# A change to a kernel

A Trainium2 kernel in raw Bass. Each change is traced through the code before it is run; then its result is given, and at the end why.

## The inputs

From the reference program:

~~~python
kernel_name = 'mk_xattn_ffn_d4_seqx_r4_557b29'
~~~

The reference program's inputs, by name, type and shape:

~~~text
x: float32 [4, 512, 256]
ctx_1024: float32 [4, 512, 256]
mask_BxSxS2_ff0: float32 [4, 512, 512]
L0_xattn_Wq: float32 [256, 256]
L0_xattn_Wk: float32 [256, 256]
L0_xattn_Wv: float32 [256, 256]
L0_xattn_Wo: float32 [256, 256]
L0_ffn_attention_mask: float32 [4, 1, 1024, 1024]
L0_ffn_position_ids: int32 [4, 1024]
L0_ffn_router_w: float32 [256, 1]
L0_ffn_router_b: float32 [1]
L0_ffn_wq: float32 [256, 256]
L0_ffn_wk: float32 [256, 256]
L0_ffn_wv: float32 [256, 256]
L0_ffn_wo: float32 [256, 256]
L0_ffn_w1: float32 [256, 1024]
L0_ffn_w2: float32 [1024, 256]
L0_ffn_ln1: float32 [256]
L0_ffn_ln2: float32 [256]
L1_ffn_clip_x: float32 [1]
L1_ffn_clip_down: float32 [1]
L1_ffn_w_gate: float32 [704, 256]
L1_ffn_w_up: float32 [704, 256]
L1_ffn_w_down: float32 [256, 704]
L2_xattn_Wq: float32 [256, 256]
L2_xattn_bq: float32 [256]
L2_xattn_Wk: float32 [256, 256]
L2_xattn_bk: float32 [256]
L2_xattn_Wv: float32 [256, 256]
L2_xattn_bv: float32 [256]
L2_xattn_Wo: float32 [256, 256]
L2_xattn_bo: float32 [256]
L2_ffn_w_router: float32 [8, 256]
L2_ffn_w1_stack: float32 [8, 256, 256]
L2_ffn_w2_stack: float32 [8, 256, 256]
L2_ffn_ws1: float32 [512, 256]
L2_ffn_ws2: float32 [256, 512]
L3_xattn_ln_g: float32 [256]
L3_xattn_ln_b: float32 [256]
L3_xattn_cln_g: float32 [256]
L3_xattn_cln_b: float32 [256]
L3_xattn_Wq: float32 [256, 1024]
L3_xattn_Wkv: float32 [256, 128]
L3_xattn_Wout: float32 [1024, 256]
L3_xattn_W1: float32 [256, 2048]
L3_xattn_W2: float32 [1024, 256]
L3_ffn_gate_w: float32 [8, 256]
L3_ffn_w1: float32 [8, 256, 704]
L3_ffn_w2: float32 [8, 704, 256]
L3_ffn_w3: float32 [8, 256, 704]
~~~

## The kernel

This version passes the check below. Parts that the changes do not touch are left out, as marked.

~~~python
from contextlib import ExitStack
import concourse.bass as bass
from concourse import mybir
ALU = mybir.AluOpType
ACT = mybir.ActivationFunctionType
AX = mybir.AxisListType.X
F32 = mybir.dt.float32
F16 = mybir.dt.float16
BF16 = mybir.dt.bfloat16
I32 = mybir.dt.int32
P = 128
B = 4
S = 512
D = 256
TT = S // P
DC = D // P
NEG = -3.0e38
ROUND = 12582912.0
# ... lines 19 to 32 stand in the diff
    def __init__(self, eng, sem, base=0):
        self.eng, self.sem, self.base, self.n = eng, sem, base, 0
    def __call__(self, ins):
        self.n += 1
        ins.then_inc(self.sem, 1)
        self.eng.wait_ge(self.sem, self.base + self.n)
# ... lines 39 to 41 left out
        self.sem, self.names, self.next = sem, names, 0
# ... lines 43 to 46 left out
    def wait(self, eng, name, it=0):
# ... lines 48 to 50 left out
    def __init__(self, st, tag="", eps=1e-5):
        self.st, self.nc, self.core, self.eps = st, st.nc, st.core, eps
# ... lines 53 to 83 left out
        self.nc, self.dram = nc, dram
# ... lines 85 to 87 left out
        self.ps = ctx.enter_context(nc.psum_tensor("ps", [P, 8, S], F32))
def load_stage(core):
    nc = core.nc
    with Stage(core, "load") as st:
# ... lines 92 to 98 left out
        def _(pool):
# ... lines 100 to 102 left out
            nc.gpsimd.affine_select(out=core.ident[:], in_=core.ident[:], compare_op=ALU.not_equal, fill=1.0,
                                    base=0, pattern=[[-1, P]], channel_multiplier=1).then_inc(made, 1)
# ... lines 105 to 112 left out
def transpose_tokens(nc, core, src, bank, c, inc):
    for j in range(TT):
        last = nc.tensor.transpose(core.ps[:, bank, j * P:(j + 1) * P], src[:, j, c * P:(c + 1) * P], core.ident[:])
    last.then_inc(inc, 1)
def sigmoid_attention_stage(core):
    nc, dram = core.nc, core.dram
# ... lines 119 to 138 stand in the diff
        @block.sync
        def _(sp):
# ... lines 141 to 146 stand in the diff
        @block.gpsimd
        def _(pool):
            with pool.Fori(0, B) as b:
                norm.pool(pool, b)
        @block.tensor
# ... lines 152 to 158 stand in the diff
                def claim():
                    n = ring[0]
# ... lines 161 to 166 stand in the diff
                        last = nc.tensor.matmul(core.ps[:, bank, :], w[:, c, g * P:(g + 1) * P], rhs[:, c, :],
                                                start=(c == 0), stop=(c == DC - 1))
                    last.then_inc(ring_full, 1)
                pe.wait_ge(ctx_in, b * 16 + 16)
                for g in range(HG):
                    project(wk, g, ctxT)
                for j in range(TT):
                    bank = claim()
                    for c in range(DC):
                        last = nc.tensor.matmul(core.ps[:, bank, :], ctxT[:, c, j * P:(j + 1) * P], wv[:, c, :],
                                                start=(c == 0), stop=(c == DC - 1))
                    last.then_inc(ring_full, 1)
# ... lines 179 to 212 stand in the diff
                        last = nc.tensor.matmul(core.ps[:, bank, 0:D], oT[:, g, j * P:(j + 1) * P], wo[:, g, :],
# ... lines 214 to 250 stand in the diff
    HALF = 64
    T2 = 2
    H, HD = 16, 16
    HG, STRIP = 4, 32
    F = 1024
    FT = F // P
    NA = D + 2
    with Stage(core, "l0f") as st:
# ... lines 259 to 267 left out
        base = st.sb("slot_base", [B, 1])
# ... lines 269 to 289 left out
        qT, kT = (st.sb(n, [P, HG, T2 * P]) for n in ("qT", "kT"))
        prob = st.sb("prob", [P, H, P])
# ... lines 292 to 294 left out
        oT = st.sb("oT", [P, DC, T2 * P])
# ... lines 296 to 298 left out
        small_in, weights_in, mask_in = st.sem("small_in"), st.sem("weights_in"), st.sem("mask_in")
# ... lines 300 to 315 left out
        def _(sp):
            sp.dma_start(rw[:], dram["l0f_rw"].to_broadcast([P, D])).then_inc(small_in, 16)
            sp.dma_start(rb[:], dram["l0f_rb"].to_broadcast([P, 1])).then_inc(small_in, 16)
            sp.dma_start(freq[:], dram["rope_freq"].to_broadcast([P, HD // 2])).then_inc(small_in, 16)
            sp.dma_start(pos[:], dram["pos"]).then_inc(small_in, 16)
            sp.dma_start(base[:], dram["slot_base"]).then_inc(small_in, 16)
            sp.dma_start(ln1[:], dram["l0f_ln1"]).then_inc(small_in, 16)
            sp.dma_start(ln2[:], dram["l0f_ln2"]).then_inc(small_in, 16)
            for dst, name in ((wq, "l0f_wq"), (wk, "l0f_wk"), (wv, "l0f_wv"), (wo, "l0f_wo"), (w1, "l0f_w1"), (w2, "l0f_w2")):
                sp.dma_start(dst[:], dram[name].rearrange("(c p) n -> p c n", p=P)).then_inc(weights_in, 16)
# ... lines 326 to 351 left out
        def _(pe):
            ident = core.ident
            ps = core.ps
            pe.sem_inc(mask_used, 1)
# ... lines 356 to 375 left out
            with pe.Fori(0, B) as b:
# ... lines 377 to 384 left out
                pe.sem_inc(mask_used, 1)
# ... lines 386 to 399 left out
            pe.wait_ge(weights_in, 16 * 6)
# ... lines 401 to 417 left out
            for t in range(T2):
                ve_s.wait(pe, "kT")
                if t:
                    ve_s.wait(pe, "o0")
                for r in range(4):
                    for g in range(HG):
                        last = nc.tensor.matmul(ps[:, 2 + r, g * P:(g + 1) * P],
                                                qT[r * STRIP:(r + 1) * STRIP, g, t * P:(t + 1) * P],
                                                kT[r * STRIP:(r + 1) * STRIP, g, t * P:(t + 1) * P], start=True, stop=True,
                                                tile_position=(r * STRIP, 0))
                pe_s.done(last, f"scores{t}")
                ve_s.wait(pe, f"probs{t}")
# ... lines 430 to 441 left out
            ve_s.wait(pe, "oT")
# ... lines 443 to 470 left out
        def _(dve):
            ps = core.ps
            V = nc.vector
            dve.sem_inc(half_free, 1)
# ... lines 475 to 565 left out
            for bank, dst, name in ((3, q, "q"), (4, k, "k")):
                pe_s.wait(dve, name)
                for t in range(T2):
                    src = ps[:, bank, t * D:(t + 1) * D].rearrange("p (h d) -> p h d", h=H)
# ... lines 570 to 609 left out
            pe_s.wait(dve, "oT")
            ve_s.done(V.tensor_copy(oT[:], ps[:, 7, :].rearrange("p (c s) -> p c s", c=DC)), "oT")
# ... lines 612 to 627 left out
def causal_attention_stage(core):
    nc, dram = core.nc, core.dram
    SCALE = D ** -0.5
    with Stage(core, "l1x") as st:
        norm = Norm(st)
        xn = st.sb("xn", [P, TT, D])
        xnT = st.sb("xnT", [P, DC, S])
        ctx = st.sb("ctx", [P, 2, TT, D])
        ctxT = st.sb("ctxT", [P, 2, DC, S])
        future = st.sb("future", [P, P])
        prob = st.sb("prob", [P, TT, S])
# ... lines 639 to 650 left out
        def _(sp):
            with sp.Fori(0, B // 2) as pair:
                for i in range(2):
                    sp.wait_ge(row_used, pair * 2 + i + 1)
                    sp.dma_start(ctx[:, i, :, :], dram["ctx"][pair * 2 + i].rearrange("(j p) d -> p j d", p=P)).then_inc(ctx_in[i], 16)
                    sp.dma_start(ctxT[:, i, :, :], dram["ctxT"][pair * 2 + i].rearrange("(c p) s -> p c s", p=P)).then_inc(ctx_in[i], 16)
        @block.gpsimd
        def _(pool):
            nc.gpsimd.memset(future[:], 0.0).then_inc(zeroed, 1)
            pool.wait_ge(zeroed, 1)
            nc.gpsimd.affine_select(out=future[:], in_=future[:], compare_op=ALU.is_ge, fill=NEG,
                                    base=0, pattern=[[-1, P]], channel_multiplier=1).then_inc(future_made, 1)
# ... lines 663 to 665 left out
        def _(pe):
            ps = core.ps
            pe.sem_inc(row_used, 2)
            with pe.Fori(0, B // 2) as pair:
                for i in range(2):
# ... lines 671 to 699 left out
                    pe.sem_inc(row_used, 1)
# ... lines 701 to 709 left out
        def _(dve):
            ps, V = core.ps, nc.vector
            dve.wait_ge(future_made, 1)
            with dve.Fori(0, B) as b:
# ... lines 714 to 716 left out
                for q in range(TT):
                    pe_s.wait(dve, f"scores{q}", b)
                    own = ps[:, q, q * P:(q + 1) * P]
# ... lines 720 to 734 left out
def quantised_ffn_stage(core):
    nc, dram = core.nc, core.dram
    F = 704
    FT = -(-F // P)
    rows = [min(P, F - f * P) for f in range(FT)]
    QMAX = 127.0
    SLOTS = 3
    with Stage(core, "l1f") as st:
# ... lines 743 to 765 left out
        own, whole, scale, inv = (st.sb(n, [P, 2]) for n in ("own", "whole", "scale", "inv"))
        part = st.sb("part", [P, TT, D])
        small_in, weights_in = st.sem("small_in"), st.sem("weights_in")
# ... lines 769 to 782 left out
        def _(sp):
            for n in ("gate", "up"):
                sp.dma_start(wraw[n][:, 0:FT - 1, :], dram[f"l1f_{n}"][0:(FT - 1) * P, :].rearrange("(f p) d -> p f d", p=P)
                             ).then_inc(weights_in, 16)
                sp.dma_start(wraw[n][0:rows[-1], FT - 1, :], dram[f"l1f_{n}"][(FT - 1) * P:F, :]).then_inc(weights_in, 16)
# ... lines 788 to 801 left out
        def _(act):
            act.wait_ge(small_in, 32)
            nc.scalar.activation(ratio[:], clip[:], ACT.Sigmoid).then_inc(act_ratio, 1)
            with act.Fori(0, B) as b:
                for f, m in enumerate(rows):
                    act.wait_ge(both_full, b * FT + f + 1)
                    act.wait_ge(hidden_ready, b * FT + max(f + 1, SLOTS))
                    nc.scalar.activation(silu[0:m, f % SLOTS, :], core.ps[0:m, 2 * (f % SLOTS), :], ACT.Silu,
                                         scale=gate_scale[0:m, f:f + 1]).then_inc(silu_ready, 1)
# ... lines 811 to 855 left out
        def _(dve):
# ... lines 857 to 880 left out
            for n in ("gate", "up", "down"):
                tiles = [(c, P) for c in range(DC)] if n == "down" else list(enumerate(rows))
                for f, m in tiles:
# ... lines 884 to 887 left out
                    if n != "down":
                        dst = gate_scale if n == "gate" else up_scale
# ... lines 890 to 907 left out
            with dve.Fori(0, B) as b:
# ... lines 909 to 917 left out
                dve.wait_ge(hidden_ready, (b + 1) * FT + SLOTS)
# ... lines 919 to 923 left out
            with dve.Fori(0, B) as b:
                chain = Chain(dve, ve_h, b * 2)
                levels(chain, hq[:], hT[:, :, bass.ds(b * S, S)], inv[:, 1:2], hr[:]).then_inc(hq_ready, 1)
                for j in range(TT):
                    dve.wait_ge(down_full, b * TT + j + 1)
                    V.tensor_tensor(part[:, j, :], ps[:, 6 + j % 2, 0:D], out_row[:], ALU.mult).then_inc(rows_out, 1)
# ... lines 930 to 934 left out
def autocorrelation_stage(core):
    nc, dram = core.nc, core.dram
    BEST = 12
    with Stage(core, "l2x") as st:
        norm = Norm(st)
        xn = st.sb("xn", [P, TT, D])
        xnT = st.sb("xnT", [P, DC, S])
# ... lines 942 to 955 left out
        part = st.sb("part", [P, TT, D])
        rows = dram["delay_rows"]
        weights_in, bias_in, ctx_in, ctx_used = (st.sem(n) for n in ("weights_in", "bias_in", "ctx_in", "ctx_used"))
# ... lines 959 to 973 left out
        def _(sp):
            for dst, name in ((wq, "l2x_Wq"), (wk, "l2x_Wk"), (wv, "l2x_Wv"), (wo, "l2x_Wo"),
                              (basis, "dft_basis"), (inverse, "dft_inverse")):
                sp.dma_start(dst[:], dram[name].rearrange("(c p) n -> p c n", p=P)).then_inc(weights_in, 16)
            for dst, name in ((bq, "l2x_bq"), (bk, "l2x_bk"), (bv, "l2x_bv"), (bo, "l2x_bo")):
                sp.dma_start(dst[:], dram[name].to_broadcast([P, D])).then_inc(bias_in, 16)
            with sp.Fori(0, B) as b:
                sp.wait_ge(ctx_used, b + 1)
                sp.dma_start(ctxT[:], dram["ctxT"][b].rearrange("(c p) s -> p c s", p=P)).then_inc(ctx_in, 16)
            ve_m.wait(sp, "gain")
            for i in range(2):
                sp.dma_start(rows[:, i * S:(i + 1) * S], gain[:]).then_inc(rows_out, 16)
            sp.wait_ge(rows_out, 32)
            for b in range(B):
                for j in range(TT):
                    src = bass.AP(tensor=rows.tensor, offset=b * 2 * S + S - j * P - (P - 1), ap=[[1, P], [1, S]])
                    sp.dma_start(circulant[:, b, j, :], src).then_inc(circulant_in, 16)
            with sp.Fori(0, B) as b:
                sp.wait_ge(ctx_used, b + 1 + B)
# ... lines 993 to 1006 left out
        def _(pe):
            ps = core.ps
            pe.sem_inc(ctx_used, 1)
            pe.wait_ge(weights_in, 16 * 6)
            with pe.Fori(0, B) as b:
# ... lines 1012 to 1028 left out
                pe.sem_inc(ctx_used, 1)
# ... lines 1030 to 1040 left out
            with pe.Fori(0, B) as b:
# ... lines 1042 to 1050 left out
                pe.sem_inc(ctx_used, 1)
# ... lines 1052 to 1064 left out
        def _(dve):
# ... lines 1066 to 1096 left out
            with dve.Fori(0, B) as b:
# ... lines 1098 to 1108 left out
                V.tensor_tensor(rows_now, rows_now, part[:], ALU.add).then_inc(summed, 1)
                dve.wait_ge(summed, b + 1)
class Router:
    def __init__(self, st, name):
        self.st, self.nc, self.core, self.w_name = st, st.nc, st.core, name
        self.norm = Norm(st)
        self.xn = st.sb("xn", [P, TT, D])
        self.xnT = st.sb("xnT", [P, DC, S])
# ... lines 1117 to 1119 left out
        self.probs = st.sb("probs", [P, B * TT, 16])
# ... lines 1121 to 1135 left out
        nc, ps = self.nc, self.core.ps
# ... lines 1137 to 1150 left out
    def scalar(self, act):
        nc = self.nc
        with act.Fori(0, B) as b:
            self.ve.wait(act, "xT", b)
            nc.scalar.activation(self.xT[:, b, :, :], self.xnT[:], ACT.Copy).then_inc(self.kept, 1)
        act.wait_ge(self.centred, 1)
        nc.scalar.activation(self.logits[:], self.logits[:], ACT.Exp).then_inc(self.exp_done, 1)
    def vector(self, dve):
        V, ps = self.nc.vector, self.core.ps
# ... lines 1160 to 1170 left out
        shape = [P, B * TT, 8]
# ... lines 1172 to 1189 left out
def relu_experts_stage(core):
    nc, dram = core.nc, core.dram
    E, FT = 10, 2
    ROUND_E = 2
    UNITS = ROUND_E * B
    with Stage(core, "l2f") as st:
# ... lines 1196 to 1201 left out
        weights_in = [st.sem(f"weights_in{i}") for i in range(ROUND_E)]
# ... lines 1203 to 1207 left out
        def _(sp):
            router.sync(sp)
            with sp.Fori(0, E // ROUND_E) as r:
                for i in range(ROUND_E):
                    sp.wait_ge(weights_used[i], r + 1)
                    sp.dma_start(w1[:, i, :, :], dram["l2f_w1"][r * ROUND_E + i].rearrange("(c p) f -> p c f", p=P)
                                 ).then_inc(weights_in[i], 16)
                    sp.dma_start(w2[:, i, :, :], dram["l2f_w2"][r * ROUND_E + i].rearrange("(c p) f -> p c f", p=P)
                                 ).then_inc(weights_in[i], 16)
# ... lines 1217 to 1220 left out
        def _(pe):
            ps = core.ps
            for i in range(ROUND_E):
                pe.sem_inc(weights_used[i], 1)
            router.tensor(pe)
            with pe.Fori(0, E // ROUND_E) as r:
                def up(u):
                    i, b = divmod(u, B)
                    if b == 0:
                        pe.wait_ge(weights_in[i], r * 32 + 32)
# ... lines 1231 to 1237 left out
                def down(u):
# ... lines 1239 to 1246 left out
                    if b == B - 1:
                        pe.wait_ge(rows_done, (r * UNITS + u) * TT + TT + 4)
                        pe.sem_inc(weights_used[i], 1)
# ... lines 1250 to 1255 left out
        def _(act):
            act.sem_inc(relu_ready, 4)
# ... lines 1258 to 1266 left out
        def _(dve):
            ps, V = core.ps, nc.vector
            dve.sem_inc(hidden_ready, 4)
            dve.sem_inc(rows_done, 4)
# ... lines 1271 to 1276 left out
            with dve.Fori(0, E // ROUND_E) as r:
# ... lines 1278 to 1285 left out
                def add(u):
                    i, b = divmod(u, B)
                    for j in range(TT):
# ... lines 1289 to 1291 left out
                        V.scalar_tensor_tensor(out=core.x[:, t, :], in0=ps[:, 4 + j, 0:D],
                                               scalar=weight[:, t, bass.ds(r * ROUND_E + i, 1)], in1=core.x[:, t, :],
                                               op0=ALU.mult, op1=ALU.add).then_inc(rows_done, 1)
# ... lines 1295 to 1299 left out
def gated_experts_stage(core):
    nc, dram = core.nc, core.dram
    E, F = 8, 704
    FT = -(-F // P)
    rows = [min(P, F - f * P) for f in range(FT)]
    ROUND_E = 2
    UNITS = ROUND_E * B
    with Stage(core, "l3f") as st:
# ... lines 1308 to 1310 left out
        score = st.sb("score", [P, E, B * TT])
# ... lines 1312 to 1316 left out
        weights_in = [st.sem(f"weights_in{i}") for i in range(ROUND_E)]
# ... lines 1318 to 1325 left out
        def _(sp):
# ... lines 1327 to 1330 left out
            with sp.Fori(0, E // ROUND_E) as r:
                for i in range(ROUND_E):
                    e = r * ROUND_E + i
                    sp.wait_ge(weights_used[i], r + 1)
                    for dst, name in ((w1, "l3f_w1"), (w3, "l3f_w3")):
                        sp.dma_start(dst[:, i, :, :], dram[name][e].rearrange("(c p) f -> p c f", p=P)
                                     ).then_inc(weights_in[i], 16)
                    sp.dma_start(scores[:, i, :, :], dram["score_rows"][bass.ds(e, 1), :].to_broadcast([P, B * S])
                                 ).then_inc(weights_in[i], 16)
                    sp.dma_start(w2[:, i, 0:FT - 1, :], dram["l3f_w2"][e, 0:(FT - 1) * P, :].rearrange("(f p) d -> p f d", p=P)
                                 ).then_inc(weights_in[i], 16)
                    sp.dma_start(w2[0:rows[-1], i, FT - 1, :], dram["l3f_w2"][e, (FT - 1) * P:F, :]).then_inc(weights_in[i], 16)
# ... lines 1343 to 1346 left out
        def _(pe):
            ps = core.ps
            for i in range(ROUND_E):
                pe.sem_inc(weights_used[i], 1)
            router.tensor(pe)
            pe.wait_ge(scores_ready, 1)
            nc.tensor.transpose(ps[:, 3, 0:P], score[:].rearrange("p e t -> p (e t)"), core.ident[:]).then_inc(scoreT_full, 1)
            pe.wait_ge(scoreT_ready, 1)
            with pe.Fori(0, E // ROUND_E) as r:
                def up(u):
                    i, b = divmod(u, B)
                    if b == 0:
                        pe.wait_ge(weights_in[i], r * 80 + 80)
# ... lines 1360 to 1368 left out
                def down(u):
# ... lines 1370 to 1377 left out
                    if b == B - 1:
                        pe.wait_ge(rows_done, (r * UNITS + u) * TT + TT + 4)
                        pe.sem_inc(weights_used[i], 1)
# ... lines 1381 to 1396 left out
        def _(dve):
            ps, V = core.ps, nc.vector
            dve.sem_inc(hidden_ready, 2)
            dve.sem_inc(rows_done, 4)
# ... lines 1401 to 1405 left out
            with dve.Fori(0, E // ROUND_E) as r:
                def scale(u):
                    i, b = divmod(u, B)
                    if b == 0:
                        dve.wait_ge(weights_in[i], r * 80 + 80)
# ... lines 1411 to 1422 left out
                def add(u):
# ... lines 1424 to 1438 left out
def parallel_attention_stage(core):
    nc, dram = core.nc, core.dram
    H, HD = 16, 64
    HP = H // 2
    FT = 8
    UNITS = H * TT
    LAG_T, LAG_O = 3, 4
    RING = 2 * DC + 2 + HP + HP + HP + TT
    with Stage(core, "l3x") as st:
        norm1, norm2, normc = Norm(st), Norm(st, "_again"), Norm(st, "_ctx")
        wq, w1 = st.sb("wq", [P, DC, H * HD]), st.sb("w1", [P, DC, 2 * FT * P])
        wk, wv = st.sb("wk", [P, DC, P]), st.sb("wv", [P, DC, HD])
        wout, w2 = st.sb("wout", [P, HP, D]), st.sb("w2", [P, FT, D])
        gains = st.sb("gains", [P, 4, DC])
        xn = st.sb("xn", [P, TT, D])
# ... lines 1454 to 1462 stand in the diff
        prob, probT = st.sb("prob", [P, 4, S]), st.sb("probT", [P, 4, S])
        neg_max, total, inv = (st.sb(n, [P, H, TT]) for n in ("neg_max", "total", "inv"))
        o = st.sb("o", [P, TT, H, HD])
# ... lines 1466 to 1472 stand in the diff
        copied = [st.sem("probT_by_act"), st.sem("probT_by_vector")]
        block = st.block()
        @block.sync
        def _(sp):
            for dst, name in ((wq, "l3x_wq"), (wk, "l3x_wk"), (wv, "l3x_wv"), (w1, "l3x_w1"), (wout, "l3x_wout"), (w2, "l3x_w2")):
                sp.dma_start(dst[:], dram[name].rearrange("(c p) n -> p c n", p=P)).then_inc(weights_in, 16)
            sp.dma_start(gains[:], dram["l3x_gains"]).then_inc(small_in, 16)
            with sp.Fori(0, B) as b:
                sp.wait_ge(batch_done, b + 1)
                sp.dma_start(ctx[:], dram["ctx"][b].rearrange("(j p) d -> p j d", p=P)).then_inc(ctx_in, 16)
# ... lines 1483 to 1490 left out
        def _(pe):
            ps = core.ps
            pe.sem_inc(batch_done, 1)
            pe.sem_inc(turned, 4)
            pe.sem_inc(out_done, 4)
            pe.wait_ge(weights_in, 16 * 6)
            with pe.Fori(0, B) as b:
                ring = [0]
                def claim():
                    n = ring[0]
                    ring[0] += 1
                    pe.wait_ge(ring_free, b * RING + n + 1)
                    return 6 + n % 2
                def emptied():
                    pe.wait_ge(ring_free, b * RING + ring[0] + 2)
# ... lines 1506 to 1510 left out
                bank = claim()
                for c in range(DC):
                    last = nc.tensor.matmul(ps[:, bank, :], wk[:, c, :], cnT[:, c, :], start=(c == 0), stop=(c == DC - 1))
                last.then_inc(ring_full, 1)
                bank = claim()
# ... lines 1516 to 1519 left out
                last.then_inc(ring_full, 1)
                for g in range(HP):
                    bank = claim()
                    for c in range(DC):
                        last = nc.tensor.matmul(ps[:, bank, :], wq[:, c, g * P:(g + 1) * P], xnT[:, c, :],
                                                start=(c == 0), stop=(c == DC - 1))
                    last.then_inc(ring_full, 1)
                for f in range(FT):
                    pe.wait_ge(hidden_ready, b * FT + max(f + 1, 3))
                    for i in range(2):
                        for c in range(DC):
                            last = nc.tensor.matmul(ps[:, 2 * (f % 3) + i, :], w1[:, c, (i * FT + f) * P:(i * FT + f + 1) * P],
                                                    xnT[:, c, :], start=(c == 0), stop=(c == DC - 1))
                    last.then_inc(both_full, 1)
                emptied()
                pe.wait_ge(hidden_ready, (b + 1) * FT + 3)
# ... lines 1536 to 1545 stand in the diff
                        pe.wait_ge(copied[t % 2], b * (UNITS // 2) + t // 2 + 1)
                        for s in range(TT):
                            last = nc.tensor.transpose(ps[:, 2 + t % 4, s * P:(s + 1) * P], prob[:, t % 4, s * P:(s + 1) * P],
                                                       core.ident[:])
                        last.then_inc(turned, 1)
                    n = u - LAG_O
                    if n >= 0:
                        h, j = divmod(n, TT)
                        if n % (2 * TT) == 0:
                            bank = claim()
                        pe.wait_ge(copied[n % 2], b * (UNITS // 2) + n // 2 + 1 + 2)
                        at = ((h % 2) * TT + j) * HD
                        for s in range(TT):
                            last = nc.tensor.matmul(ps[:, bank, at:at + HD], probT[:, n % 4, s * P:(s + 1) * P], v[:, s, :],
                                                    start=(s == 0), stop=(s == TT - 1))
                        last.then_inc(out_done, 1)
                emptied()
                for g in range(HP):
                    bank = claim()
                    for j in range(TT):
                        last = nc.tensor.transpose(ps[:, bank, j * P:(j + 1) * P], o[:, j, 2 * g:2 * g + 2, :], core.ident[:])
                    last.then_inc(ring_full, 1)
                emptied()
# ... lines 1569 to 1575 stand in the diff
                    last.then_inc(ring_full, 1)
                emptied()
                pe.sem_inc(batch_done, 1)
                assert ring[0] == RING
        @block.scalar
        def _(act):
            ps = core.ps
# ... lines 1583 to 1588 stand in the diff
                    nc.scalar.activation(silu[:, f % 3, :], ps[:, 2 * (f % 3) + 1, :], ACT.Silu).then_inc(silu_ready, 1)
                for u in range(UNITS + LAG_T):
                    if u < UNITS:
                        act.wait_ge(biased_ready, b * UNITS + u + 1 + 2)
                        act.wait_ge(turned, b * UNITS + u + 1)
                        nc.scalar.activation(prob[:, u % 4, :], biased[:, u % 4, :], ACT.Exp, scale=-1.0,
# ... lines 1595 to 1597 left out
                    if t >= 0 and t % 2 == 0:
                        act.wait_ge(turned, b * UNITS + t + 1 + 4)
                        act.wait_ge(out_done, b * UNITS + t + 1)
                        nc.scalar.activation(probT[:, t % 4, :], ps[:, 2 + t % 4, :], ACT.Copy).then_inc(copied[0], 1)
        @block.vector
        def _(dve):
            ps, V = core.ps, nc.vector
            dve.sem_inc(ring_free, 2)
            dve.sem_inc(hidden_ready, 3)
            dve.sem_inc(biased_ready, 2)
            dve.sem_inc(copied[1], 2)
            dve.wait_ge(small_in, 16)
            with dve.Fori(0, B) as b:
                ring, full = [0], [0]
                def take():
                    ring[0] += 1
                    full[0] += 1
                    dve.wait_ge(ring_full, b * (RING - HP) + full[0])
                    return 6 + (ring[0] - 1) % 2
                norm1.vector(dve, b, lambda j: core.x[:, b * TT + j, :], lambda j: xn[:, j, :], xn_ready)
                dve.wait_ge(xn_ready, b + 1)
                norm2.vector(dve, b, lambda j: xn[:, j, :], lambda j: xn2[:, j, :], xn2_ready)
                dve.wait_ge(ctx_in, b * 16 + 16)
                normc.vector(dve, b, lambda j: ctx[:, j, :], lambda j: ctx[:, j, :], cn_ready)
                for k, dst in enumerate((xnT, cnT)):
# ... lines 1623 to 1632 stand in the diff
                dve.wait_ge(mask_in, b * 16 + 16)
                def rows(g):
                    ring[0] += 1
                    bank = 6 + (ring[0] - 1) % 2
                    dve.wait_ge(out_done, b * UNITS + 2 * TT * (g + 1) + 4)
                    V.reciprocal(inv[:, 2 * g:2 * g + 2, :], total[:, 2 * g:2 * g + 2, :]).then_inc(inv_ready, 1)
                    dve.wait_ge(inv_ready, b * HP + g + 1)
                    for i in range(2):
                        last = V.tensor_tensor(o[:, :, 2 * g + i, :],
                                               ps[:, bank, i * TT * HD:(i + 1) * TT * HD].rearrange("p (j d) -> p j d", d=HD),
                                               inv[:, 2 * g + i, :].unsqueeze(2).to_broadcast([P, TT, HD]), ALU.mult)
                    last.then_inc(ring_free, 1)
                for u in range(UNITS + LAG_T):
                    if u < UNITS:
                        h, j = divmod(u, TT)
                        dve.wait_ge(scores_full, b * UNITS + u + 1)
                        dve.wait_ge(exp_done, b * UNITS + u + 1)
                        dve.nop(nofuse=True)
                        V.tensor_tensor_reduce(out=biased[:, u % 4, :], in0=ps[:, u % 2, :], in1=mask[:, j, :], scale=-1.0,
                                               scalar=3.0e38, op0=ALU.add, op1=ALU.min,
# ... lines 1653 to 1655 left out
                        dve.wait_ge(turned, b * UNITS + t + 1 + 4)
                        dve.wait_ge(out_done, b * UNITS + t + 1)
                        V.tensor_copy(probT[:, t % 4, :], ps[:, 2 + t % 4, :]).then_inc(copied[1], 1)
                    n = u - LAG_T - 3
                    if n >= 0 and n % (2 * TT) == 2 * TT - 1:
# ... lines 1661 to 1667 stand in the diff
def build(nc, dram, out):
    with ExitStack() as ctx:
        core = Core(nc, ctx, dram)
        load_stage(core)
        sigmoid_attention_stage(core)
# ... lines 1673 to 1676 left out
        relu_experts_stage(core)
        parallel_attention_stage(core)
        gated_experts_stage(core)
        store_stage(core, out)
def lay_out(inputs):
# ... lines 1682 to 1695 stand in the diff
        "l0x_wo": strips(a["L0_xattn_Wo"]).T,
    }
    arrays |= {
        "pos": a["L0_ffn_position_ids"][:, 0:S].reshape(B, TT, P).transpose(2, 0, 1).reshape(P, B * TT),
        "attention_mask": a["L0_ffn_attention_mask"][:, 0, 0:S, 0:S],
        "slot_base": np.array([[0], [64], [0], [64]], np.float32),
        "rope_freq": (np.float32(1) / np.float32(10000) ** (np.arange(0, 16, 2, dtype=np.float32) / np.float32(16)))[None],
        "l0f_rw": a["L0_ffn_router_w"].T,
        "l0f_rb": a["L0_ffn_router_b"][None],
        "l0f_ln1": a["L0_ffn_ln1"].reshape(DC, P).T,
        "l0f_ln2": a["L0_ffn_ln2"].reshape(DC, P).T,
# ... lines 1707 to 1746 left out
def kernel(**inputs):
# ... lines 1748 to 1751 left out
    dram = {k: nc.dram_tensor(f"in_{k}", v.shape, mybir.dt.from_np(v.dtype), kind="ExternalInput").ap()
            for k, v in arrays.items()}
    out = nc.dram_tensor("out_x", (B, S, D), F32, kind="ExternalOutput").ap()
    dram["delay_rows"] = nc.dram_tensor("delay_rows", (B, 2 * S), F32).ap()
    dram["score_rows"] = nc.dram_tensor("score_rows", (8, B * S), F32).ap()
# ... lines 1757 to 1759 left out
~~~

## The check

Each version is built for the chip and then run in the instruction-level simulator with its race detector on. The run must end, and the outputs must be finite and agree with the reference within bounds. A version can fail by a data race, a semaphore race, a deadlock, NaN or inf, wrong values, a read of memory that it has not written, or a refusal by the build. The simulator fills memory that was never written with NaN and refuses most reads of bytes that still belong to an earlier tile.

## Change 1, to the kernel above

~~~diff
--- before.py
+++ after.py
@@ -19,14 +19,19 @@
 class Stage:
     def __init__(self, core, name):
         self.core, self.nc, self.name, self.ctx = core, core.nc, name, ExitStack()
+        self.sems = []
     def __enter__(self):
         return self
     def __exit__(self, *exc):
-        return self.ctx.__exit__(*exc)
+        done = self.ctx.__exit__(*exc)
+        self.nc.clear_and_free_semaphores(self.sems)
+        self.nc.all_engine_barrier()
+        return done
     def sb(self, name, shape, dt=F32):
         return self.ctx.enter_context(self.nc.sbuf_tensor(f"{self.name}_{name}", shape, dt))
     def sem(self, name):
-        return self.ctx.enter_context(self.nc.semaphore(f"{self.name}_{name}"))
+        self.sems.append(self.nc.alloc_semaphore(f"{self.name}_{name}"))
+        return self.sems[-1]
     def block(self):
         return self.ctx.enter_context(self.nc.Block())
 class Chain:
@@ -119,20 +124,27 @@
     HG = 4
     UNITS = HG * TT * 2
     SLOTS = 3
+    LATE = 2
     RING = DC + 3 * HG + HG + TT
+    HALF = 16
     with Stage(core, "l0x") as st:
         norm = Norm(st)
         wq, wk, wv = (st.sb(n, [P, DC, HG * P]) for n in ("wq", "wk", "wv"))
         wo = st.sb("wo", [P, HG, D])
+        lo_rows = st.sb("lo_rows", [P, 1])
         xn = st.sb("xn", [P, TT, D])
         xnT = st.sb("xnT", [P, DC, S])
         ctxT = st.sb("ctxT", [P, DC, S])
-        kT, qT, oT = (st.sb(n, [P, HG, S]) for n in ("kT", "qT", "oT"))
-        v = st.sb("v", [P, TT, HG * P])
+        k_hi, k_lo, q_hi, q2 = (st.sb(n, [P, HG, S], F16) for n in ("k_hi", "k_lo", "q_hi", "q2"))
+        oT = st.sb("oT", [P, HG, S])
+        v = st.sb("v", [P, TT, 4 * HG, 2, HALF], F16)
         prob = st.sb("prob", [P, SLOTS, 2, S])
+        p_hi, p_lo = (st.sb(n, [P, SLOTS, 2, S], F16) for n in ("p_hi", "p_lo"))
         weights_in, ctx_in, ctx_used = st.sem("weights_in"), st.sem("ctx_in"), st.sem("ctx_used")
         xn_ready, ring_full, ring_free = st.sem("xn_ready"), st.sem("ring_full"), st.sem("ring_free")
+        hi_ready = st.sem("hi_ready")
         scores_ready, probs_ready, probs_used = st.sem("scores_ready"), st.sem("probs_ready"), st.sem("probs_used")
+        p_hi_ready, p_lo_ready = st.sem("p_hi_ready"), st.sem("p_lo_ready")
         block = st.block()
         def ring_bank(n):
             return 6 + n % 2
@@ -141,6 +153,7 @@
             for dst, name in ((wk, "l0x_wk"), (wq, "l0x_wq"), (wv, "l0x_wv")):
                 sp.dma_start(dst[:], dram[name].rearrange("(c p) n -> p c n", p=P)).then_inc(weights_in, 16)
             sp.dma_start(wo[:], dram["l0x_wo"].rearrange("(g p) n -> p g n", p=P)).then_inc(weights_in, 16)
+            sp.dma_start(lo_rows[:], dram["lo_rows"]).then_inc(weights_in, 16)
             with sp.Fori(0, B) as b:
                 sp.wait_ge(ctx_used, b + 1)
                 sp.dma_start(ctxT[:], dram["ctxT"][b].rearrange("(c p) s -> p c s", p=P)).then_inc(ctx_in, 16)
@@ -152,7 +165,7 @@
         def _(pe):
             pe.sem_inc(ctx_used, 1)
             pe.sem_inc(probs_used, SLOTS)
-            pe.wait_ge(weights_in, 64)
+            pe.wait_ge(weights_in, 80)
             with pe.Fori(0, B) as b:
                 base = b * RING
                 ring = [0]
@@ -161,6 +174,8 @@
                     ring[0] += 1
                     pe.wait_ge(ring_free, base + n + 1)
                     return ring_bank(n)
+                def emptied():
+                    pe.wait_ge(ring_free, base + ring[0] + 2)
                 def project(w, g, rhs):
                     bank = claim()
                     for c in range(DC):
@@ -179,34 +194,38 @@
                 pe.wait_ge(xn_ready, b + 1)
                 for c in range(DC):
                     transpose_tokens(nc, core, xn, claim(), c, ring_full)
-                pe.wait_ge(ring_free, base + ring[0] + 2)
+                emptied()
+                pe.sem_inc(ctx_used, 1)
                 for g in range(HG):
                     project(wq, g, xnT)
-                pe.wait_ge(ring_free, base + ring[0] + 2)
+                emptied()
                 units = [(g, j, h) for g in range(HG) for j in range(TT) for h in range(2)]
                 def score(u):
                     g, j, h = units[u]
                     pe.wait_ge(probs_ready, b * UNITS + max(u + 1, SLOTS))
                     for i in range(2):
                         r = 32 * (2 * h + i)
-                        last = nc.tensor.matmul(core.ps[:, 2 * (u % SLOTS) + i, :], kT[r:r + 32, g, j * P:(j + 1) * P],
-                                                qT[r:r + 32, g, :], start=True, stop=True)
+                        for part, k in enumerate((k_hi, k_lo)):
+                            last = nc.tensor.matmul(core.ps[:, 2 * (u % SLOTS) + i, :], k[r:r + 32, g, j * P:(j + 1) * P],
+                                                    q2[r:r + 32, g, :], start=(part == 0), stop=(part == 1))
                     last.then_inc(scores_ready, 1)
-                score(0)
-                score(1)
+                for u in range(SLOTS):
+                    score(u)
                 for u, (g, j, h) in enumerate(units):
-                    if u + 2 < UNITS:
-                        score(u + 2)
+                    if u + SLOTS < UNITS:
+                        score(u + SLOTS)
                     if (j, h) == (0, 0):
                         bank = claim()
-                    pe.wait_ge(probs_ready, b * UNITS + u + 1 + SLOTS)
-                    for i in range(2):
-                        r = 32 * (2 * h + i)
-                        last = nc.tensor.matmul(core.ps[r:r + 32, bank, :], v[:, j, g * P + r:g * P + r + 32],
-                                                prob[:, u % SLOTS, i, :], start=(j == 0), stop=(j == TT - 1),
-                                                tile_position=(0, r))
+                    pe.wait_ge(p_lo_ready, b * UNITS + u + 1 + SLOTS)
+                    for part, probs in enumerate((p_hi, p_lo)):
+                        for i in range(2):
+                            head = 2 * h + i
+                            r = 32 * head
+                            last = nc.tensor.matmul(core.ps[r:r + 32, bank, :], v[:, j, 4 * g + head, :, :],
+                                                    probs[:, u % SLOTS, i, :], start=(j == 0 and part == 0),
+                                                    stop=(j == TT - 1 and part == 1), tile_position=(0, r))
                     last.then_inc(probs_used, 1)
-                pe.wait_ge(ring_free, base + ring[0] + 2)
+                emptied()
                 for j in range(TT):
                     bank = claim()
                     for g in range(HG):
@@ -214,37 +233,74 @@
                                                 start=(g == 0), stop=(g == HG - 1))
                     last.then_inc(ring_full, 1)
                 assert ring[0] == RING
-                pe.sem_inc(ctx_used, 1)
         @block.scalar
         def _(act):
             act.sem_inc(probs_ready, SLOTS)
             with act.Fori(0, B) as b:
+                def hi(n, dst, src):
+                    act.wait_ge(ring_full, b * (RING - HG) + n + 1)
+                    nc.scalar.activation(dst, src(core.ps[:, ring_bank(n), :]), ACT.Copy).then_inc(hi_ready, 1)
+                for g in range(HG):
+                    hi(g, k_hi[:, g, :], lambda full: full)
+                for j in range(TT):
+                    hi(HG + j, v[:, j, :, 0, :], lambda full: full.rearrange("p (h a d) -> p h a d", a=2, d=HALF)[:, :, 0, :])
+                for g in range(HG):
+                    hi(HG + TT + DC + g, q_hi[:, g, :], lambda full: full)
                 for u in range(UNITS):
                     act.wait_ge(scores_ready, b * UNITS + u + 1)
-                    act.wait_ge(probs_used, b * UNITS + max(u + 1, SLOTS))
+                    act.wait_ge(p_lo_ready, b * UNITS + max(u + 1, SLOTS))
                     nc.scalar.activation(prob[:, u % SLOTS, :, :], core.ps[:, 2 * (u % SLOTS):2 * (u % SLOTS) + 2, :],
                                          ACT.Sigmoid, scale=0.25).then_inc(probs_ready, 1)
         @block.vector
         def _(dve):
+            V = nc.vector
             dve.sem_inc(ring_free, 2)
+            dve.sem_inc(p_lo_ready, SLOTS)
+            dve.wait_ge(weights_in, 80)
             with dve.Fori(0, B) as b:
-                ring, full = [0], [0]
+                ring, full, his = [0], [0], [0]
                 def take():
                     ring[0] += 1
                     full[0] += 1
                     dve.wait_ge(ring_full, b * (RING - HG) + full[0])
                     return ring_bank(ring[0] - 1)
+                def take_split():
+                    his[0] += 1
+                    bank = take()
+                    dve.wait_ge(hi_ready, b * (2 * HG + TT) + his[0])
+                    return bank
                 norm.vector(dve, b, lambda j: core.x[:, b * TT + j, :], lambda j: xn[:, j, :], xn_ready)
-                for dst in (kT, v, xnT, qT):
-                    for g in range(dst.shape[1]):
-                        nc.vector.tensor_copy(dst[:, g, :], core.ps[:, take(), :]).then_inc(ring_free, 1)
                 for g in range(HG):
+                    V.tensor_tensor(k_lo[:, g, :], core.ps[:, take_split(), :], k_hi[:, g, :], ALU.subtract
+                                    ).then_inc(ring_free, 1)
+                for j in range(TT):
+                    own = core.ps[:, take_split(), :].rearrange("p (h a d) -> p h a d", a=2, d=HALF)[:, :, 1, :]
+                    V.tensor_tensor(v[:, j, :, 1, :], own, v[:, j, :, 0, :], ALU.subtract).then_inc(ring_free, 1)
+                for c in range(DC):
+                    V.tensor_copy(xnT[:, c, :], core.ps[:, take(), :]).then_inc(ring_free, 1)
+                for g in range(HG):
+                    V.scalar_tensor_tensor(out=q2[:, g, :], in0=q_hi[:, g, :], scalar=lo_rows[:, 0:1],
+                                           in1=core.ps[:, take_split(), :], op0=ALU.mult, op1=ALU.add).then_inc(ring_free, 1)
+                def rows(g):
                     ring[0] += 1
                     dve.wait_ge(probs_used, b * UNITS + SLOTS + (g + 1) * UNITS // HG)
-                    nc.vector.tensor_copy(oT[:, g, :], core.ps[:, ring_bank(ring[0] - 1), :]).then_inc(ring_free, 1)
+                    V.tensor_copy(oT[:, g, :], core.ps[:, ring_bank(ring[0] - 1), :]).then_inc(ring_free, 1)
+                for u in range(UNITS + 1):
+                    if u < UNITS:
+                        dve.wait_ge(probs_ready, b * UNITS + u + 1 + SLOTS)
+                        dve.wait_ge(probs_used, b * UNITS + max(u + 1, SLOTS))
+                        V.tensor_copy(p_hi[:, u % SLOTS, :, :], prob[:, u % SLOTS, :, :]).then_inc(p_hi_ready, 1)
+                    if u >= 1:
+                        n = u - 1
+                        dve.wait_ge(p_hi_ready, b * UNITS + n + 1)
+                        V.tensor_tensor(p_lo[:, n % SLOTS, :, :], prob[:, n % SLOTS, :, :], p_hi[:, n % SLOTS, :, :],
+                                        ALU.subtract).then_inc(p_lo_ready, 1)
+                        if n % (UNITS // HG) == LATE and n > LATE:
+                            rows(n // (UNITS // HG) - 1)
+                rows(HG - 1)
                 for j in range(TT):
-                    nc.vector.tensor_tensor(core.x[:, b * TT + j, :], core.x[:, b * TT + j, :],
-                                            core.ps[:, take(), 0:D], ALU.add).then_inc(ring_free, 1)
+                    V.tensor_tensor(core.x[:, b * TT + j, :], core.x[:, b * TT + j, :],
+                                    core.ps[:, take(), 0:D], ALU.add).then_inc(ring_free, 1)
 def mixture_of_depths_stage(core):
     nc, dram = core.nc, core.dram
     K = S // 8
@@ -1454,9 +1510,10 @@
         xn2 = st.sb("xn2", [P, TT, D])
         xnT, cnT = st.sb("xnT", [P, DC, S]), st.sb("cnT", [P, DC, S])
         ctx, mask = st.sb("ctx", [P, TT, D]), st.sb("mask", [P, TT, S])
-        kT = st.sb("kT", [P, S])
+        k_hi, k_lo = st.sb("k_hi", [P, S], F16), st.sb("k_lo", [P, S], F16)
         v = st.sb("v", [P, TT, HD])
-        qT = st.sb("qT", [P, HP, S])
+        q2 = st.sb("q2", [P, H, S], F16)
+        oT = st.sb("oT", [P, HP, S])
         silu = st.sb("silu", [P, 3, S])
         hT = st.sb("hT", [P, FT, S])
         biased = st.sb("biased", [P, 4, S])
@@ -1466,7 +1523,7 @@
         weights_in, small_in, ctx_in, mask_in = (st.sem(n) for n in ("weights_in", "small_in", "ctx_in", "mask_in"))
         batch_done = st.sem("batch_done")
         xn_ready, xn2_ready, cn_ready = st.sem("xn_ready"), st.sem("xn2_ready"), st.sem("cn_ready")
-        ring_full, ring_free = st.sem("ring_full"), st.sem("ring_free")
+        ring_full, ring_free, hi_ready = st.sem("ring_full"), st.sem("ring_free"), st.sem("hi_ready")
         both_full, silu_ready, hidden_ready = st.sem("both_full"), st.sem("silu_ready"), st.sem("hidden_ready")
         scores_full, biased_ready, exp_done = st.sem("scores_full"), st.sem("biased_ready"), st.sem("exp_done")
         turned, out_done, inv_ready = st.sem("turned"), st.sem("out_done"), st.sem("inv_ready")
@@ -1536,10 +1593,11 @@
                 for u in range(UNITS + LAG_O):
                     if u < UNITS:
                         h, j = divmod(u, TT)
-                        r = HD * (h % 2)
                         pe.wait_ge(biased_ready, b * UNITS + u + 1)
-                        nc.tensor.matmul(ps[:, u % 2, :], qT[r:r + HD, h // 2, j * P:(j + 1) * P], kT[r:r + HD, :],
-                                         start=True, stop=True).then_inc(scores_full, 1)
+                        for part, k in enumerate((k_hi, k_lo)):
+                            last = nc.tensor.matmul(ps[:, u % 2, :], q2[:, h, j * P:(j + 1) * P], k[:],
+                                                    start=(part == 0), stop=(part == 1))
+                        last.then_inc(scores_full, 1)
                     t = u - LAG_T
                     if 0 <= t < UNITS:
                         pe.wait_ge(exp_done, b * UNITS + t + 1 + 4)
@@ -1569,7 +1627,7 @@
                 for j in range(TT):
                     bank = claim()
                     for g in range(HP):
-                        nc.tensor.matmul(ps[:, bank, 0:D], qT[:, g, j * P:(j + 1) * P], wout[:, g, :], start=(g == 0), stop=False)
+                        nc.tensor.matmul(ps[:, bank, 0:D], oT[:, g, j * P:(j + 1) * P], wout[:, g, :], start=(g == 0), stop=False)
                     for f in range(FT):
                         last = nc.tensor.matmul(ps[:, bank, 0:D], hT[:, f, j * P:(j + 1) * P], w2[:, f, :],
                                                 start=False, stop=(f == FT - 1))
@@ -1583,6 +1641,15 @@
             act.sem_inc(exp_done, 4)
             act.sem_inc(copied[0], 2)
             with act.Fori(0, B) as b:
+                act.wait_ge(ring_full, b * (RING - HP) + 2 * DC + 1)
+                nc.scalar.activation(k_hi[:], ps[:, 6 + 2 * DC % 2, :], ACT.Copy).then_inc(hi_ready, 1)
+                for g in range(HP):
+                    n = 2 * DC + 2 + g
+                    act.wait_ge(ring_full, b * (RING - HP) + n + 1)
+                    for i in range(2):
+                        last = nc.scalar.activation(q2[0:HD, 2 * g + i, :], ps[i * HD:(i + 1) * HD, 6 + n % 2, :], ACT.Copy,
+                                                    scale=HD ** -0.5)
+                    last.then_inc(hi_ready, 1)
                 for f in range(FT):
                     act.wait_ge(both_full, b * FT + f + 1)
                     act.wait_ge(hidden_ready, b * FT + max(f + 1, 3))
@@ -1623,10 +1690,18 @@
                     for c in range(DC):
                         V.tensor_scalar(dst[:, c, :], ps[:, take(), :], gains[:, 2 * k, c:c + 1], gains[:, 2 * k + 1, c:c + 1],
                                         ALU.mult, ALU.add).then_inc(ring_free, 1)
-                V.tensor_copy(kT[:], ps[:, take(), :]).then_inc(ring_free, 1)
+                bank = take()
+                dve.wait_ge(hi_ready, b * (HP + 1) + 1)
+                V.tensor_tensor(k_lo[:], ps[:, bank, :], k_hi[:], ALU.subtract).then_inc(ring_free, 1)
                 V.tensor_copy(v[:], ps[:, take(), 0:TT * HD].rearrange("p (j d) -> p j d", j=TT)).then_inc(ring_free, 1)
                 for g in range(HP):
-                    V.tensor_scalar(qT[:, g, :], ps[:, take(), :], HD ** -0.5, None, ALU.mult).then_inc(ring_free, 1)
+                    bank = take()
+                    dve.wait_ge(hi_ready, b * (HP + 1) + g + 2)
+                    for i in range(2):
+                        last = V.scalar_tensor_tensor(out=q2[HD:P, 2 * g + i, :], in0=ps[i * HD:(i + 1) * HD, bank, :],
+                                                      scalar=HD ** -0.5, in1=q2[0:HD, 2 * g + i, :],
+                                                      op0=ALU.mult, op1=ALU.subtract)
+                    last.then_inc(ring_free, 1)
                 for f in range(FT):
                     dve.wait_ge(silu_ready, b * FT + f + 1)
                     V.tensor_tensor(hT[:, f, :], silu[:, f % 3, :], ps[:, 2 * (f % 3), :], ALU.mult).then_inc(hidden_ready, 1)
@@ -1661,7 +1736,7 @@
                         rows(n // (2 * TT))
                 rows(HP - 1)
                 for g in range(HP):
-                    V.tensor_copy(qT[:, g, :], ps[:, take(), :]).then_inc(ring_free, 1)
+                    V.tensor_copy(oT[:, g, :], ps[:, take(), :]).then_inc(ring_free, 1)
                 for j in range(TT):
                     V.tensor_tensor(core.x[:, b * TT + j, :], core.x[:, b * TT + j, :], ps[:, take(), 0:D], ALU.add
                                     ).then_inc(ring_free, 1)
@@ -1682,14 +1757,13 @@
     import numpy as np
     a = {k: np.asarray(v) for k, v in inputs.items()}
     def strips(w):
-        out = np.zeros((D, 16, 32), w.dtype)
-        out[:, :, 0:16] = w.reshape(D, 16, 16)
-        return out.reshape(D, 512)
+        return np.repeat(w.reshape(D, 16, 1, 16), 2, 2).reshape(D, 512)
     arrays = {
         "x": a["x"],
         "ctx": a["ctx_1024"],
         "ctxT": a["ctx_1024"].transpose(0, 2, 1),
         "ctxT_back": a["ctx_1024"].transpose(0, 2, 1).reshape(B, D, TT, P)[:, :, :, ::-1].reshape(B, D, S),
+        "lo_rows": np.where(np.arange(P) % 32 < 16, 0.0, -1.0).astype(np.float32)[:, None],
         "l0x_wq": strips(a["L0_xattn_Wq"].T),
         "l0x_wk": strips(a["L0_xattn_Wk"].T),
         "l0x_wv": strips(a["L0_xattn_Wv"].T),
~~~

### Trace

1. Hunks in order.
- `Stage`: semaphores come from `alloc_semaphore`; exit closes the stack, then clears, then calls `all_engine_barrier`.
- l0x buffers: F16 `k_hi, k_lo, q_hi, q2, v, p_hi, p_lo`, plus `lo_rows`; new `hi_ready, p_hi_ready, p_lo_ready`; `weights_in` threshold 80.
- l0x PE: early `ctx_used`, scores in two parts, three scores ahead, PV in two parts.
- l0x ACT: `hi` copies out of banks 6/7. DVE: splits, `rows` moved inside the unit loop.
- l3x: `k_hi/k_lo`, `q2`, `oT`, `hi_ready`, full-height score matmuls, ACT reads of banks 6/7.
- Host: `strips` duplicates columns; `lo_rows` added.

2. Stage exit. Could the clear meet a live wait? `block()` is entered last on the stack, so it leaves first; the clear follows in program text and a barrier stands before the next stage. The internals of block exit and of the clear are not printed. Nothing printed allows a next-stage increment to precede that barrier. `sem` still returns one handle per name.

3. `weights_in` in l0x: wk, wq, wv, wo, lo_rows give 5*16=80. PE and DVE both wait for 80, so `lo_rows` has landed before DVE reads it.

4. l0x ring numbers. RING=2+12+4+4=22: k 0-3, v 4-7, xnT 8-9, q 10-13, rows 14-17, out 18-21. `ring_full` grows by 18 per batch. ACT waits `b*18+n+1`, with q at HG+TT+DC+g=10+g. All ACT indices come before the rows items, so count and index agree. Since 22 is even, bank parity carries over.

5. Do ACT and DVE or PE meet in bank 6 or 7? For n=0, ACT reads bank 6 after `ring_full`>=1; DVE waits `hi_ready`>=1, then reads and frees. PE claims n=2 only at `ring_free`>=3, which is 2 plus item 0's free. ACT at n=2 needs that matmul's increment, so bank 6 always has one user. For n=1 the bank is 7. `hi_ready` rises 4+4+4=12 per batch, equal to `2*HG+TT`. Batch 1's first wait is 13, matching. No collision.

6. `ctx_used` moved up. Does SP overwrite `ctxT` under a matmul? `emptied()` at ring[0]=10 waits base+12, which is all ten items freed, so the k and v projections are complete. No later instruction in the batch reads `ctxT`. SP's batch 1 DMA needs `ctx_used`>=2, after PE passed `ctx_in`>=16, so two loads never share the count.

7. Unit loop semaphores, b=0, all three seeded with 3. DVE u=0: `probs_ready`>=4, `probs_used`>=3. ACT u=3: `p_lo_ready`>=4, unit 0's `p_lo` done, so `prob` slot 0 is free. Unit 0's `p_hi` read of `prob` also finished, because DVE waited `p_hi_ready`>=1 before `p_lo`. DVE u=3: `probs_used`>=4, PV(0) done, so `p_hi` slot 0 is free; the `p_lo` slot inherits it. PE PV(u): `p_lo_ready`>=u+4, correct. At b=1, u=0 the thresholds 35 mean all 32 earlier units; `p_hi_ready` has no seed and waits 33.

8. Deadlock? PE at u waits inside `score(u+3)` for ACT u. ACT u needs `p_lo(u-3)`, which follows `p_hi(u-2)`, which needs ACT u-2 and PV(u-5), already issued. PV(u) needs `p_lo(u)`, after `p_hi(u+1)`: ACT u+1 needs score(u+1), issued, and `p_lo(u-2)`. At u=31, DVE iteration 32 has no `p_hi`, so `p_lo(31)` follows at once. The chain closes.

9. `rows` placement. n%8==2 with n>2: n=10, 18, 26 run rows 0, 1, 2; row 3 follows the loop. rows(0) waits `probs_used`>=11, PV(7), whose `p_lo` was issued earlier. PE claims ring item 16 at u=16 with `ring_free`>=17, needing item 14's free, given at n=10. Item 17 at u=24 needs rows(1) at n=18. Both arrive before the claiming unit requires them.

10. PSUM accumulation. Scores: per bank, part 0 starts and part 1 stops, same row tile. Row tiles r and r+32 use different banks. The bank's next user, u+3, waits for ACT. PV: each head has its own 32-partition quadrant; first write j=0 part 0 starts, last j=3 part 1 stops. Interleaving i=0,1 touches separate quadrants, which the Trainium skill's PSUM page calls independent zero regions.

11. Values. `strips` repeats 16 columns. K rows are k,k; `q2` is fp16(q) where `lo_rows`=0 and q-q_hi where -1. Hence (k_hi+k_lo)(q_hi+q_lo). `v[...,0,:]` is high and `v[...,1,:]` the remainder; the matmul's 32 columns yield both, and `wo` with repeated rows sums them. p_hi+p_lo restores the probability. All 32 rows of each strip are written.

12. Reuse over batches. ACT rewrites `k_hi` after `ring_full` of the next batch, an increment from a PE matmul issued after all old scores; matmuls complete in program order. DVE's reads of `k_hi` and `q_hi` precede the `ring_free` that led there. `v` and `q2` follow the same chain.

13. l3x ring. RING=4+2+8+8+8+4=34, full per batch 26. k is item 4, `6 + 2 * DC % 2`=6; ACT waits 5. q is item 6+g. `hi_ready` gives 9 per batch; DVE waits 1, then g+2, last 9; batch 1 begins at 10. ACT at g=0 uses bank 6 only after DVE freed item 4, because PE's claim required it. v, item 5, is DVE only.

14. l3x operands. ACT copies partitions 64..127 to 0..63 for i=1; DVE takes in0 in PSUM, in1 `q2[0:64]` in SBUF and writes 64..127. Starts are multiples of 32, with one PSUM and one SBUF tensor input, so the two-SBUF-input quadrant hazard is absent. Only the second ACT copy increments; the Trainium skill's TensorE page gives ScalarE a strict FIFO, and both copies stand before it. The former code sliced `kT` at r=0 or 64, so k is present in both halves and the 128-row contraction gives q_hi·k+q_lo·k for each part. PE passes `emptied()` before scores, covering all frees.

15. `oT` now holds the turned output; DVE writes, `emptied()` follows, PE reads. Its next write is a batch later, behind `ring_full`. Space: printed l3x buffers come to about 167 KiB, plus 16 KiB `x`; Norm scratch is not printed. That is well below 208 KiB. Mixed F32/F16 elementwise inputs convert on load; matmul pairs are both F16 or both F32.

16. Nothing found fails. The riskiest new access is ACT reading banks 6/7 beside DVE and PE; `dve.wait_ge(hi_ready, ...)` before the `ring_free` of each item that ACT reads closes it. Residual doubt lies in the unprinted semaphore clear and builder checks. The forecast is a pass.

Verdict before the run: it passes the check (chance of passing: 84 in 100).

### Result

The version passed the check.

## Why change 1 passed

A near version failed with a semaphore race:

~~~text
SemaphoreRace: SP (I-80) increments semaphore 102:l0x_weights_in from 0 to 16 but is not ordered after Pool (I-76), which cleared it: on hardware the increment may land before that and be discarded.
~~~

From that version to this one:

~~~diff
--- before.py
+++ after.py
@@ -26,4 +26,5 @@
         done = self.ctx.__exit__(*exc)
         self.nc.clear_and_free_semaphores(self.sems)
+        self.nc.all_engine_barrier()
         return done
     def sb(self, name, shape, dt=F32):
~~~

The easiest place to break is the stage boundary. Semaphores are now cleared and freed at exit, and the next stage may allocate the same numbers. `self.nc.clear_and_free_semaphores(self.sems)` runs on Pool, as the message shows. The next stage begins on SP with `sp.dma_start(...).then_inc(weights_in, 16)`, which waits on nothing in l0x. The Trainium skill's big-picture page says each engine has its own instruction stream and synchronises only through semaphores, so program text does not put SP after Pool.

The near version lacks only `self.nc.all_engine_barrier()` after the clear. Its message names SP (I-80) raising 102:`l0x_weights_in` from 0 to 16, unordered after the clear by Pool (I-76). That clear is likely the load stage's exit, with the number reused by l0x. The message states the deciding rule: such an increment may land before the clear and be discarded. In l0x that would leave `pe.wait_ge(weights_in, 80)` and the same wait on DVE one increment short (not run). With the barrier, SP starts l0x only after the clear.

Inside the stages, `dve.wait_ge(hi_ready, ...)` keeps DVE's read of a split bank behind ACT's read. PE reclaims that bank only after DVE's `ring_free`.

On a chip. No chip run of this version is shown, and a pass in the simulator leaves that open.

The trace in hindsight. The forecast was right. Step 2 decided it: it placed the clear before the barrier and the barrier before the next stage's increments. Step 16 nevertheless named the ACT reads of banks 6/7 as riskiest, while the near run broke at the boundary. The ring totals 22 and 34, `ring_full` per batch 18 and 26, `hi_ready` per batch 12 and 9, and l3x's 167 KiB all recount. The pass settles, for the checker, the doubt in steps 2 and 16 about the unprinted clear and the builder's checks. Step 2 rested partly on the left-out internals of block exit and of the clear; step 15 left Norm's scratch uncounted.

To carry over. When a change makes stages clear and free their semaphores for reuse, check that an all-engine barrier stands after the clear, before any engine of the next stage can increment; follow in particular a DMA queue whose first instruction waits on nothing.
